# A hand-synchronised, software-pipelined kernel for two transformer layers: causal attention with a split-bf16 score path, followed by a token-shift gated FFN, on all five engines

A Trainium2 kernel in raw Bass, reviewed for correctness before it was run.

## The reference

~~~python
import numpy as np
import jax
import jax.numpy as jnp
def _softmax(x, axis=-1):
    return jax.nn.softmax(x, axis=axis)
def _gelu(x):
    return jax.nn.gelu(x, approximate=True)
def _silu(x):
    return jax.nn.silu(x)
def _sigmoid(x):
    return jax.nn.sigmoid(x)
def _layernorm(x, axis=-1, eps=1e-05):
    m = jnp.mean(x, axis=axis, keepdims=True)
    v = jnp.var(x, axis=axis, keepdims=True)
    return (x - m) / jnp.sqrt(v + eps)
def _scatter_add(tgt, idx, src, axis=0):
    return tgt.at[idx].add(src)
def _segment_sum(src, seg, n):
    return jax.ops.segment_sum(src, seg, n)
kernel_name = 'mk_hybrid_d1_jaxref_r8_423da1'
def setup_inputs(seed: int=0):
    np.random.seed(seed)
    _w = jnp.asarray
    def _L0_attn_a_setup():
        import jax, jax.numpy as jnp
        import numpy as np
        import math
        D_MODEL = 128
        NUM_HEADS = 16
        D_HEAD = D_MODEL // NUM_HEADS
        BATCH = 4
        SEQ = 256
        def _trunc_normal(key, shape, sd):
            return sd * jax.random.truncated_normal(key, -3.0, 3.0, shape, dtype=jnp.float32)
        key = jax.random.key(seed)
        kx, kq, kk, kv, ko = jax.random.split(key, 5)
        sd = (2.0 / (NUM_HEADS * D_HEAD + D_MODEL)) ** 0.5
        x = jax.random.normal(kx, (BATCH, SEQ, D_MODEL), dtype=jnp.float32)
        WQ = _trunc_normal(kq, (NUM_HEADS, D_HEAD, D_MODEL), sd)
        WK = _trunc_normal(kk, (NUM_HEADS, D_HEAD, D_MODEL), sd)
        WV = _trunc_normal(kv, (NUM_HEADS, D_HEAD, D_MODEL), sd)
        WO = _trunc_normal(ko, (NUM_HEADS, D_MODEL, D_HEAD), sd)
        return {'x': x, 'WQ': WQ, 'WK': WK, 'WV': WV, 'WO': WO}
    _L0_attn_a_in = _L0_attn_a_setup()
    def _L0_attn_b_setup():
        import jax, jax.numpy as jnp
        import numpy as np
        B, S, E, H = (2, 256, 128, 16)
        D = E // H
        def _rope(x):
            s, d = (x.shape[-2], x.shape[-1])
            inv_freq = 1.0 / 10000.0 ** (jnp.arange(0, d, 2, dtype=jnp.float32) / d)
            freqs = jnp.arange(s, dtype=jnp.float32)[:, None] * inv_freq[None, :]
            cos, sin = (jnp.cos(freqs), jnp.sin(freqs))
            x1, x2 = (x[..., 0::2], x[..., 1::2])
            o1 = x1 * cos - x2 * sin
            o2 = x2 * cos + x1 * sin
            return jnp.stack([o1, o2], axis=-1).reshape(x.shape)
        key = jax.random.key(seed)
        kx, kq, kk, kv, ko = jax.random.split(key, 5)
        std = 1.0 / np.sqrt(E)
        return {'x': jax.random.normal(kx, (B, S, E), dtype=jnp.float32), 'W_q': jax.random.normal(kq, (E, E), dtype=jnp.float32) * std, 'W_k': jax.random.normal(kk, (E, E), dtype=jnp.float32) * std, 'W_v': jax.random.normal(kv, (E, E), dtype=jnp.float32) * std, 'W_o': jax.random.normal(ko, (E, E), dtype=jnp.float32) * std}
    _L0_attn_b_in = _L0_attn_b_setup()
    def _L0_ffn_setup():
        import jax, jax.numpy as jnp
        import numpy as np
        DIM = 128
        def _reference_tuple_inner(x, W_r, W_k, W_v, mu_r, mu_k):
            B, T, C = x.shape
            x_prev = jnp.concatenate([jnp.zeros((B, 1, C), x.dtype), x[:, :-1, :]], axis=1)
            xr = mu_r * x + (1.0 - mu_r) * x_prev
            xk = mu_k * x + (1.0 - mu_k) * x_prev
            r = jax.nn.sigmoid(jnp.einsum('btc,dc->btd', xr, W_r))
            k = jnp.einsum('btc,dc->btd', xk, W_k)
            k_act = jnp.square(jax.nn.relu(k))
            out = r * jnp.einsum('btc,dc->btd', k_act, W_v)
            new_state = x[:, -1, :]
            return (out, new_state)
        key = jax.random.key(seed)
        ks = jax.random.split(key, 6)
        B, T, C = (8, 256, DIM)
        x = jax.random.normal(ks[0], (B, T, C), dtype=jnp.float32)
        s = 1.0 / np.sqrt(C)
        W_r = jax.random.uniform(ks[1], (C, C), jnp.float32, -s, s)
        W_k = jax.random.uniform(ks[2], (C, C), jnp.float32, -s, s)
        W_v = jax.random.uniform(ks[3], (C, C), jnp.float32, -s, s)
        mu_r = jax.random.uniform(ks[4], (C,), jnp.float32)
        mu_k = jax.random.uniform(ks[5], (C,), jnp.float32)
        return {'x': x, 'W_r': W_r, 'W_k': W_k, 'W_v': W_v, 'mu_r': mu_r, 'mu_k': mu_k}
    _L0_ffn_in = _L0_ffn_setup()
    _d = {'L0_attn_a_x': _L0_attn_a_in['x'], 'L0_attn_a_WQ': _L0_attn_a_in['WQ'], 'L0_attn_a_WK': _L0_attn_a_in['WK'], 'L0_attn_a_WV': _L0_attn_a_in['WV'], 'L0_attn_a_WO': _L0_attn_a_in['WO'], 'L0_attn_b_W_q': _L0_attn_b_in['W_q'], 'L0_attn_b_W_k': _L0_attn_b_in['W_k'], 'L0_attn_b_W_v': _L0_attn_b_in['W_v'], 'L0_attn_b_W_o': _L0_attn_b_in['W_o'], 'L0_ffn_W_r': _L0_ffn_in['W_r'], 'L0_ffn_W_k': _L0_ffn_in['W_k'], 'L0_ffn_W_v': _L0_ffn_in['W_v'], 'L0_ffn_mu_r': _L0_ffn_in['mu_r'], 'L0_ffn_mu_k': _L0_ffn_in['mu_k']}
    _x0 = _d['L0_attn_a_x']
    _d['L0_attn_a_x'] = jax.random.normal(jax.random.fold_in(jax.random.key(seed), 1), (8, 512, 128), dtype=_x0.dtype)
    del _x0
    return _d
def reference(L0_attn_a_x, L0_attn_a_WQ, L0_attn_a_WK, L0_attn_a_WV, L0_attn_a_WO, L0_attn_b_W_q, L0_attn_b_W_k, L0_attn_b_W_v, L0_attn_b_W_o, L0_ffn_W_r, L0_ffn_W_k, L0_ffn_W_v, L0_ffn_mu_r, L0_ffn_mu_k):
    def _L0_attn_a_ref(x, WQ, WK, WV, WO):
        import jax, jax.numpy as jnp
        import numpy as np
        import math
        D_MODEL = 128
        NUM_HEADS = 16
        D_HEAD = D_MODEL // NUM_HEADS
        BATCH = 4
        SEQ = 256
        def _trunc_normal(key, shape, sd):
            return sd * jax.random.truncated_normal(key, -3.0, 3.0, shape, dtype=jnp.float32)
        Q = jnp.einsum('bsd,hkd->bhsk', x, WQ)
        K = jnp.einsum('bsd,hkd->bhsk', x, WK)
        V = jnp.einsum('bsd,hkd->bhsk', x, WV)
        d_k = Q.shape[-1]
        scores = jnp.einsum('bhqd,bhkd->bhqk', Q, K) / math.sqrt(d_k)
        seq_len = x.shape[-2]
        causal = jnp.tril(jnp.ones((seq_len, seq_len), dtype=bool))
        scores = jnp.where(causal, scores, -jnp.inf)
        probs = jax.nn.softmax(scores, axis=-1)
        attn = jnp.einsum('bhqk,bhkv->bhqv', probs, V)
        return jnp.einsum('bhsv,hdv->bsd', attn, WO)
    def _L0_attn_b_ref(x, W_q, W_k, W_v, W_o):
        import jax, jax.numpy as jnp
        import numpy as np
        B, S, E, H = (2, 256, 128, 16)
        D = E // H
        def _rope(x):
            s, d = (x.shape[-2], x.shape[-1])
            inv_freq = 1.0 / 10000.0 ** (jnp.arange(0, d, 2, dtype=jnp.float32) / d)
            freqs = jnp.arange(s, dtype=jnp.float32)[:, None] * inv_freq[None, :]
            cos, sin = (jnp.cos(freqs), jnp.sin(freqs))
            x1, x2 = (x[..., 0::2], x[..., 1::2])
            o1 = x1 * cos - x2 * sin
            o2 = x2 * cos + x1 * sin
            return jnp.stack([o1, o2], axis=-1).reshape(x.shape)
        b, s, e = x.shape
        h, d = (H, e // H)
        q = (x @ W_q.T).reshape(b, s, h, d).transpose(0, 2, 1, 3)
        k = (x @ W_k.T).reshape(b, s, h, d).transpose(0, 2, 1, 3)
        v = (x @ W_v.T).reshape(b, s, h, d).transpose(0, 2, 1, 3)
        q = _rope(q)
        k = _rope(k)
        attn_scale = 1.0 / np.sqrt(e)
        scores = jnp.einsum('bhsd,bhtd->bhst', q, k) * attn_scale
        causal = jnp.triu(jnp.ones((s, s), dtype=bool), k=1)
        scores = jnp.where(causal, -jnp.inf, scores)
        probs = jax.nn.softmax(scores, axis=-1)
        out = jnp.einsum('bhst,bhtd->bhsd', probs, v)
        out = out.transpose(0, 2, 1, 3).reshape(b, s, e)
        return out @ W_o.T
    def _L0_ffn_ref(x, W_r, W_k, W_v, mu_r, mu_k):
        import jax, jax.numpy as jnp
        import numpy as np
        DIM = 128
        def _reference_tuple_inner(x, W_r, W_k, W_v, mu_r, mu_k):
            B, T, C = x.shape
            x_prev = jnp.concatenate([jnp.zeros((B, 1, C), x.dtype), x[:, :-1, :]], axis=1)
            xr = mu_r * x + (1.0 - mu_r) * x_prev
            xk = mu_k * x + (1.0 - mu_k) * x_prev
            r = jax.nn.sigmoid(jnp.einsum('btc,dc->btd', xr, W_r))
            k = jnp.einsum('btc,dc->btd', xk, W_k)
            k_act = jnp.square(jax.nn.relu(k))
            out = r * jnp.einsum('btc,dc->btd', k_act, W_v)
            new_state = x[:, -1, :]
            return (out, new_state)
        return _reference_tuple_inner(x, W_r, W_k, W_v, mu_r, mu_k)[0]
    x = L0_attn_a_x
    x = x + _L0_attn_a_ref(_layernorm(x, axis=-1), L0_attn_a_WQ, L0_attn_a_WK, L0_attn_a_WV, L0_attn_a_WO)
    x = x + _L0_ffn_ref(_layernorm(x, axis=-1), L0_ffn_W_r, L0_ffn_W_k, L0_ffn_W_v, L0_ffn_mu_r, L0_ffn_mu_k)
    x = x + _L0_attn_b_ref(_layernorm(x, axis=-1), L0_attn_b_W_q, L0_attn_b_W_k, L0_attn_b_W_v, L0_attn_b_W_o)
    x = x + _L0_ffn_ref(_layernorm(x, axis=-1), L0_ffn_W_r, L0_ffn_W_k, L0_ffn_W_v, L0_ffn_mu_r, L0_ffn_mu_k)
    return x
_drawn_inputs = setup_inputs
def setup_inputs(seed=0):
    import zlib
    import numpy as np
    out = dict(_drawn_inputs(seed))
    spreads = {}
    factors = {'L0_ffn_mu_r': 3.243}
    for name, (base, spread) in spreads.items():
        noise = np.random.default_rng([zlib.crc32(name.encode()), seed]).standard_normal(out[name].shape)
        drawn = base * np.exp(spread * noise) if base else spread * noise
        out[name] = jnp.asarray(drawn.astype(out[name].dtype))
    for name, factor in factors.items():
        out[name] = (out[name] * factor).astype(out[name].dtype)
    return out
~~~

## The kernel

A first version; none has passed the check yet.

The kernel treats two layers of eight sequences as sixteen units and runs them through one pipelined body, with static prologue and epilogue bodies around an engine-level loop. Scores are formed as six products of three bf16 parts. One pass finds the causal row maximum. A second pass rebuilds the transposed scores with the negated maximum carried in three extra contraction rows, so the exponential needs no bias. A ones column in `v_aug` gives the row sums, and a single shared PSUM bank serves all projections and transposes in a fixed round order. Cumulative semaphores, with register-valued waits inside the loop, order the engines.

~~~python
from contextlib import ExitStack
import concourse.bass as bass
from concourse import mybir
F32 = mybir.dt.float32
BF16 = mybir.dt.bfloat16
ALU = mybir.AluOpType
ACT = mybir.ActivationFunctionType
AX = mybir.AxisListType
P = 128
BATCH, SEQ, DM = 8, 512, 128
HEADS, DH = 16, 8
LAYERS = 2
UNITS = LAYERS * BATCH
TILES = SEQ // P
GROUPS, GH = 4, 4
SLOTS = GROUPS
PARTS = 3
Q_TERMS = [0, 0, 0, 1, 1, 2]
K_TERMS = [0, 1, 2, 0, 1, 0]
TERM_ROWS = DH * len(Q_TERMS)
AUG_ROWS = TERM_ROWS + PARTS
HALF = 64
OW = 32
SPREADS = GH * (2 * len(Q_TERMS) - sum(q == k for q, k in zip(Q_TERMS, K_TERMS)))
EPS = 1e-5
MASKED = -3.0e38
P1_UNITS = 11
P2_UNITS = 6
P1_LIST = [(0, [0, 2, 1, 3]), (1, [0, 2]), (1, [1, 3])] + [(2, [j]) for j in range(4)] + [(3, [j]) for j in range(4)]
P2_LIST = [(0, [0]), (0, [1]), (1, [0]), (1, [1]), (2, [0, 1]), (3, [0, 1])]
P2_UP_TO = [2, 4, 5, 6]
P_OFF = [0, 512, 896, 1152]
P_LEN = 1280
P2_AT = {0: 0, 2: 1, 4: 2, 6: 3, 8: 4, 9: 5}
PV_AT = {1: 0, 3: 1, 5: 2, 7: 3}
ROUNDS = [
    [(0, "attn_t", -2, 0), (2, "max_t", -1, 3), (4, "oproj", -2, 0), (7, "xn_t", 1, 0)],
    [(1, "max_t", 0, 0), (3, "qproj", 1, 0), (5, "kproj", 1, 0), (8, "fx_t", -2, 0)],
    [(1, "max_t", 0, 1), (5, "fk", -2, 0), (7, "fr", -2, 0)],
    [(0, "onat", -1, 0), (1, "max_t", 0, 2), (3, "onat", -1, 1), (4, "onat", -1, 2), (5, "onat", -1, 3),
     (7, "fv", -2, 0), (9, "vproj", 1, 0)],
]
PER_UNIT = {"attn_t": 1, "max_t": 4, "oproj": 1, "xn_t": 1, "qproj": 1, "kproj": 1, "fx_t": 1, "fk": 1,
            "fr": 1, "onat": 4, "fv": 1, "vproj": 1}
FIRST_BODY, LOOP_FROM, LOOP_TO, LAST_BODY = -1, 2, UNITS - 1, UNITS + 1
def active(v):
    return not isinstance(v, int) or 0 <= v < UNITS
def layer_of(v):
    return v // BATCH if isinstance(v, int) else (v >> 3).with_bounds(min_val=0, max_val=LAYERS - 1)
def max_group(u, s):
    return (u, s - 1) if s >= 1 else (u - 1, 3)
def pass2_group(u, s):
    return (u, s - 2) if s >= 2 else (u - 1, s + 2)
def pv_group(u, s):
    return (u, 0) if s == 3 else (u - 1, s + 1)
def build(nc, x_d, w_d, wf_d, mu_d, rope_d, out_d):
    with ExitStack() as ctx:
        def sb(name, shape, dt=F32):
            return ctx.enter_context(nc.sbuf_tensor(name, shape, dt))
        def ps(name, shape):
            return ctx.enter_context(nc.psum_tensor(name, shape, F32))
        def sem(name):
            return ctx.enter_context(nc.semaphore(name))
        x_sb = sb("x_sb", [P, UNITS * SEQ])
        w_all = sb("w_all", [P, LAYERS * 4 * DM])
        w_qkv = sb("w_qkv", [P, 3 * DM])
        w_o = sb("w_o", [P, DM])
        w_ffn = sb("w_ffn", [P, 3 * DM])
        mu = sb("mu", [P, 2])
        rope = sb("rope", [P, LAYERS * 2 * 2 * SEQ])
        ident = sb("ident", [P, P])
        ident_b = sb("ident_b", [P, P], BF16)
        causal = sb("causal", [P, GH * P], BF16)
        eps_t = sb("eps_t", [P, TILES])
        mhalf = sb("mhalf", [P, TILES])
        bn = [sb(f"bn{i}", [P, TILES, 6]) for i in range(2)]
        mv = [sb(f"mv{i}", [P, TILES, 2]) for i in range(2)]
        ve = [sb(f"ve{i}", [P, TILES]) for i in range(2)]
        rstd = [sb(f"rstd{i}", [P, TILES]) for i in range(2)]
        xn = [sb(f"xn{i}", [P, SEQ]) for i in range(2)]
        xn_t = sb("xn_t", [P, SEQ])
        qk = sb("qk", [P, 2 * SEQ])
        qk_sw = sb("qk_sw", [P, 2 * SEQ])
        qk_rot = sb("qk_rot", [P, 2 * SEQ])
        qk_rest = sb("qk_rest", [P, 2 * SEQ])
        parts = sb("parts", [P, PARTS, 2, SEQ], BF16)
        aug = sb("aug", [P, 2, HEADS // 2, SEQ], BF16)
        v_nat = sb("v_nat", [P, TILES, HEADS, DH])
        v_aug = sb("v_aug", [P, TILES, HEADS, OW])
        nmax = [sb(f"nmax{i}", [P, TILES, 2, 2]) for i in range(2)]
        nmax_r = sb("nmax_r", [P, TILES, 2, 2])
        nmax_p = sb("nmax_p", [P, TILES, 2, 2, PARTS], BF16)
        nmax_t = sb("nmax_t", [2 * PARTS * 2, SEQ], BF16)
        probs = [sb(f"probs{i}", [P, GH, P_LEN]) for i in range(2)]
        o_t = sb("o_t", [P, GROUPS, SEQ])
        rsum = sb("rsum", [P, TILES, HEADS])
        attn = sb("attn", [P, TILES, HEADS, DH])
        attn_t = sb("attn_t", [P, SEQ])
        x_mid = sb("x_mid", [P, SEQ])
        fx = sb("fx", [P, 1 + SEQ])
        fd = sb("fd", [P, SEQ])
        f_xk = sb("f_xk", [P, SEQ])
        f_xr = sb("f_xr", [P, SEQ])
        k_relu = sb("k_relu", [P, SEQ])
        k_sq = sb("k_sq", [P, SEQ])
        gate = sb("gate", [P, SEQ])
        gate1 = sb("gate1", [P, SEQ])
        gated = sb("gated", [P, SEQ])
        p1 = ps("p1", [P, 2, 512])
        p2 = [ps(f"p2_{i}", [P, 2, 512]) for i in range(2)]
        pv = ps("pv", [P, 512])
        shared = ps("shared", [P, 512])
        shared_b = shared[:, :].bitcast(BF16)
        x_in = [sem(f"x_in{i}") for i in range(3)]
        const_in = sem("const_in")
        setup = sem("setup")
        x_ready = sem("x_ready")
        w_in, wo_in, swap_in = sem("w_in"), sem("wo_in"), sem("swap_in")
        aug_in = [sem(f"aug_in{g}") for g in range(GROUPS)]
        max_in = [sem(f"max_in{g}") for g in range(GROUPS)]
        made = {n: sem(f"made_{n}") for n in PER_UNIT}
        taken = {n: sem(f"taken_{n}") for n in PER_UNIT}
        ln_stat = [sem(f"ln_stat{i}") for i in range(2)]
        ln_mv = [sem(f"ln_mv{i}") for i in range(2)]
        ln_ve = [sem(f"ln_ve{i}") for i in range(2)]
        ln_rstd = [sem(f"ln_rstd{i}") for i in range(2)]
        ln_done = [sem(f"ln_done{i}") for i in range(2)]
        rope_c, rope_s, rope_done = sem("rope_c"), sem("rope_s"), sem("rope_done")
        part0, rest0, part1, part2 = sem("part0"), sem("rest0"), sem("part1"), sem("part2")
        v_copied = sem("v_copied")
        p1_full, p1_max = sem("p1_full"), sem("p1_max")
        max_p = sem("max_p")
        p2_full, exp_done, mask_done = sem("p2_full"), sem("exp_done"), sem("mask_done")
        pv_full, o_out = sem("pv_full"), sem("o_out")
        rsum_done = sem("rsum_done")
        f_diff, f_xk_done, f_xr_done, sq_done = sem("f_diff"), sem("f_xk_done"), sem("f_xr_done"), sem("sq_done")
        gate_done, gated_done = sem("gate_done"), sem("gated_done")
        out_done = sem("out_done")
        SETUP = 12
        block = ctx.enter_context(nc.Block())
        def wait(eng, s, value):
            if isinstance(value, int):
                if value > 0:
                    eng.wait_ge(s, value)
                return
            reg = eng.snap(eng.to_reg(value))
            eng.wait_ge(setup, SETUP)
            eng.wait_ge(s, reg)
        def bank_before(u, s, step):
            order = [(ss, st, n, du, k) for ss in range(SLOTS) for st, n, du, k in ROUNDS[ss]]
            at = [(ss, st) for ss, st, *_ in order].index((s, step))
            for back in range(1, 3 * len(order)):
                i = at - back
                body = i // len(order)
                _, _, n, du, k = order[i % len(order)]
                v = u + (body + du)
                if isinstance(v, int) and v < 0 and u + body < FIRST_BODY:
                    return None
                if active(v):
                    return taken[n], v * PER_UNIT[n] + (k + 1)
            return None
        def run(eng, body):
            for u in range(FIRST_BODY, LOOP_FROM):
                body(u)
            with eng.Fori(LOOP_FROM, LOOP_TO) as u:
                body(u)
            for u in range(LOOP_TO, LAST_BODY + 1):
                body(u)
        @block.sync
        def _(sp):
            sp.dma_start(w_all[:, :], w_d).then_inc(const_in, 16)
            xr = x_d.rearrange("b (t p) d -> b p t d", p=P)
            def load_x(b, s):
                sp.dma_start(x_sb[:, b * SEQ:(b + 1) * SEQ].rearrange("p (t d) -> p t d", d=DM), xr[b]).then_inc(s, 16)
            load_x(0, x_in[0])
            load_x(1, x_in[1])
            sp.dma_start(rope[:, :], rope_d).then_inc(const_in, 16)
            sp.dma_start(w_ffn[:, :], wf_d).then_inc(const_in, 16)
            sp.dma_start(mu[:, :], mu_d).then_inc(const_in, 16)
            sp.wait_ge(const_in, 64)
            for b in range(2, BATCH):
                load_x(b, x_in[2])
            sp.wait_ge(setup, SETUP)
            def load_w(v):
                if not active(v):
                    return
                wait(sp, made["vproj"], v)
                layer = layer_of(v)
                sp.dma_start(w_qkv[:, :], w_all[:, bass.ds(layer * (4 * DM), 3 * DM)]).then_inc(w_in, 16)
            def load_wo(v):
                if not active(v):
                    return
                wait(sp, made["oproj"], v)
                layer = layer_of(v)
                sp.dma_start(w_o[:, :], w_all[:, bass.ds(layer * (4 * DM) + 3 * DM, DM)]).then_inc(wo_in, 16)
            def swap(v):
                if not active(v):
                    return
                wait(sp, taken["qproj"], v + 1)
                wait(sp, taken["kproj"], v + 1)
                wait(sp, rope_s, v)
                for k in range(2):
                    sp.dma_start(qk_sw[k:P:2, :], qk[1 - k:P:2, :]).then_inc(swap_in, 16)
            def spread(v, g):
                if not active(v):
                    return
                wait(sp, part0, v + 1)
                wait(sp, part1, v + 1)
                wait(sp, part2, v + 1)
                wait(sp, p2_full, (v - 1) * (P2_UNITS * GROUPS) + P2_UNITS * (g + 1))
                for j in range(GH):
                    src = slice((GH * g + j) * DH, (GH * g + j + 1) * DH)
                    pair = 2 * g + j // 2
                    for t, (qp, kp) in enumerate(zip(Q_TERMS, K_TERMS)):
                        row = HALF * (j % 2) + DH * t
                        if qp == kp:
                            sp.dma_start(aug[row:row + DH, :, pair, :], parts[src, qp, :, :]).then_inc(aug_in[g], 16)
                        else:
                            sp.dma_start(aug[row:row + DH, 0, pair, :], parts[src, qp, 0, :]).then_inc(aug_in[g], 16)
                            sp.dma_start(aug[row:row + DH, 1, pair, :], parts[src, kp, 1, :]).then_inc(aug_in[g], 16)
            def put_max(v, g):
                if not active(v):
                    return
                wait(sp, taken["max_t"], v * 4 + (g + 1))
                for par in range(2):
                    row = HALF * par + TERM_ROWS
                    for jj in range(2):
                        src = nmax_t[6 * par + 3 * jj:6 * par + 3 * jj + PARTS, :]
                        sp.dma_start(aug[row:row + PARTS, 0, 2 * g + jj, :], src).then_inc(max_in[g], 16)
            def body(u):
                load_w(u + 1)
                spread(u, 1)
                put_max(u - 1, 3)
                spread(u, 2)
                put_max(u, 0)
                swap(u + 1)
                spread(u, 3)
                put_max(u, 1)
                load_wo(u - 1)
                put_max(u, 2)
                spread(u + 1, 0)
            run(sp, body)
            orr = out_d.rearrange("b (t p) d -> b p t d", p=P)
            for b in range(BATCH):
                sp.wait_ge(x_ready, 2 * BATCH + b + 1)
                sp.dma_start(orr[b], x_sb[:, b * SEQ:(b + 1) * SEQ].rearrange("p (t d) -> p t d", d=DM)).then_inc(out_done, 16)
            sp.wait_ge(out_done, 16 * BATCH)
        @block.tensor
        def _(pe):
            pe.wait_ge(setup, SETUP)
            pe.wait_ge(const_in, 64)
            def pass1(u, g, i):
                if not active(u):
                    return
                if i == 0:
                    wait(pe, aug_in[g], (u + 1) * (16 * SPREADS))
                n = GROUPS * P1_UNITS
                wait(pe, p1_max, u * n + (P1_UNITS * g + i - 1))
                bank = (P1_UNITS * g + i) % 2
                qt, heads = P1_LIST[i]
                length = (qt + 1) * P
                out = p1[:, bank, 0:len(heads) * length].rearrange("p (h k) -> p h k", h=len(heads))
                pe.matmul(out[:, :, qt * P:length], ident_b[:, :],
                          causal[:, 0:len(heads) * P].rearrange("p (h k) -> p h k", h=len(heads)),
                          start=True, stop=False, skip_group_check=True)
                for n_, j in enumerate(heads):
                    row, pair = HALF * (j % 2), 2 * g + j // 2
                    last = pe.matmul(out[:, n_, :], aug[row:row + TERM_ROWS, 0, pair, qt * P:(qt + 1) * P],
                                     aug[row:row + TERM_ROWS, 1, pair, 0:length],
                                     start=False, stop=True, skip_group_check=True)
                last.then_inc(p1_full, 1)
            def pass2(v, g, i):
                if not active(v):
                    return
                if i == 0:
                    wait(pe, max_in[g], (v + 1) * (16 * 4))
                n = GROUPS * P2_UNITS
                wait(pe, exp_done, v * n + (P2_UNITS * g + i - 1))
                kt, pairs = P2_LIST[i]
                width = SEQ - kt * P
                for m, jj in enumerate(pairs):
                    for par in range(2):
                        row, pair = HALF * par, 2 * g + jj
                        last = pe.matmul(p2[i % 2][:, par, m * width:(m + 1) * width],
                                         aug[row:row + AUG_ROWS, 1, pair, kt * P:(kt + 1) * P],
                                         aug[row:row + AUG_ROWS, 0, pair, kt * P:SEQ], start=True, stop=True)
                last.then_inc(p2_full, 1)
            def times_v(v, g, kt):
                if not active(v):
                    return
                if kt == 0:
                    wait(pe, v_copied, v * 4 + (g + 1))
                    wait(pe, o_out, v * 4 + g)
                wait(pe, mask_done, v * 16 + (4 * g + kt + 1))
                for j in range(GH):
                    last = pe.matmul(pv[OW * j:OW * (j + 1), kt * P:SEQ], v_aug[:, kt, GH * g + j, :],
                                     probs[g % 2][:, j, P_OFF[kt]:P_OFF[kt] + SEQ - kt * P],
                                     start=(kt == 0), stop=(kt == TILES - 1), tile_position=(0, OW * j))
                if kt == TILES - 1:
                    last.then_inc(pv_full, 1)
            def tile_t(i):
                return slice(i * P, (i + 1) * P)
            def shared_round(u, s, step, name, dv, k):
                v = u + dv
                if not active(v):
                    return
                before = bank_before(u, s, step)
                if before:
                    wait(pe, *before)
                if name == "xn_t":
                    wait(pe, ln_done[0], v + 1)
                    for t in range(TILES):
                        last = pe.transpose(shared[:, tile_t(t)], xn[0][:, tile_t(t)], ident[:, :])
                elif name in ("qproj", "kproj"):
                    wait(pe, taken["xn_t"], v + 1)
                    wait(pe, w_in, (v + 1) * 16)
                    w = 0 if name == "qproj" else 1
                    last = pe.matmul(shared[:, :], w_qkv[:, tile_t(w)], xn_t[:, :], start=True, stop=True)
                elif name == "vproj":
                    for t in range(TILES):
                        last = pe.matmul(shared[:, tile_t(t)], xn_t[:, tile_t(t)], w_qkv[:, tile_t(2)], start=True, stop=True)
                elif name == "max_t":
                    wait(pe, max_p, v * 16 + (4 * k + 4))
                    for t in range(TILES):
                        last = pe.transpose(shared_b[0:4 * PARTS, tile_t(t)],
                                            nmax_p[:, t, :, :, :].rearrange("p a b k -> p (a b k)"), ident_b[:, :])
                elif name == "onat":
                    wait(pe, o_out, v * 4 + 4)
                    for g in range(GROUPS):
                        last = pe.transpose(shared[:, tile_t(g)], o_t[:, g, tile_t(k)], ident[:, :])
                elif name == "attn_t":
                    for t in range(TILES):
                        last = pe.transpose(shared[:, tile_t(t)], attn[:, t, :, :].rearrange("p h d -> p (h d)"), ident[:, :])
                elif name == "oproj":
                    wait(pe, taken["attn_t"], v + 1)
                    wait(pe, wo_in, (v + 1) * 16)
                    for t in range(TILES):
                        last = pe.matmul(shared[:, tile_t(t)], attn_t[:, tile_t(t)], w_o[:, :], start=True, stop=True)
                elif name == "fx_t":
                    wait(pe, ln_done[1], v + 1)
                    for t in range(TILES):
                        last = pe.transpose(shared[:, tile_t(t)], xn[1][:, tile_t(t)], ident[:, :])
                elif name == "fk":
                    wait(pe, f_xk_done, v + 1)
                    last = pe.matmul(shared[:, :], w_ffn[:, tile_t(1)], f_xk[:, :], start=True, stop=True)
                elif name == "fr":
                    wait(pe, f_xr_done, v + 1)
                    for t in range(TILES):
                        last = pe.matmul(shared[:, tile_t(t)], f_xr[:, tile_t(t)], w_ffn[:, tile_t(0)], start=True, stop=True)
                elif name == "fv":
                    wait(pe, sq_done, v + 1)
                    for t in range(TILES):
                        last = pe.matmul(shared[:, tile_t(t)], k_sq[:, tile_t(t)], w_ffn[:, tile_t(2)], start=True, stop=True)
                last.then_inc(made[name], 1)
            def body(u):
                for s in range(SLOTS):
                    for i in range(P1_UNITS):
                        pass1(u, s, i)
                        if i in P2_AT:
                            pass2(*pass2_group(u, s), P2_AT[i])
                        if i in PV_AT:
                            times_v(*pv_group(u, s), PV_AT[i])
                        for step, name, dv, k in ROUNDS[s]:
                            if step == i:
                                shared_round(u, s, step, name, dv, k)
            run(pe, body)
        @block.scalar
        def _(act):
            act.wait_ge(setup, SETUP)
            def exps(v, g, i):
                if not active(v):
                    return
                if i == 0:
                    wait(act, pv_full, v * 4 + (g - 1))
                wait(act, p2_full, v * (GROUPS * P2_UNITS) + (P2_UNITS * g + i + 1))
                kt, pairs = P2_LIST[i]
                width = SEQ - kt * P
                if len(pairs) == 1:
                    src = p2[i % 2][:, :, 0:width]
                    dst = probs[g % 2][:, 2 * pairs[0]:2 * pairs[0] + 2, P_OFF[kt]:P_OFF[kt] + width]
                else:
                    src = p2[i % 2][:, :, 0:2 * width].rearrange("p par (jj q) -> p par jj q", jj=2)
                    dst = probs[g % 2][:, :, P_OFF[kt]:P_OFF[kt] + width].rearrange("p (jj par) q -> p par jj q", par=2)
                act.activation(dst, src, ACT.Exp).then_inc(exp_done, 1)
            def out_copy(v, g):
                if not active(v):
                    return
                wait(act, made["onat"], v * 4)
                wait(act, pv_full, v * 4 + (g + 1))
                act.copy(o_t[:, g, :], pv[:, :]).then_inc(o_out, 1)
            def take(v, name, k):
                if not active(v) or name in ("onat", "oproj", "fv"):
                    return
                if name == "xn_t":
                    wait(act, made["vproj"], v)
                    wait(act, made["xn_t"], v + 1)
                    act.copy(xn_t[:, :], shared[:, :]).then_inc(taken[name], 1)
                elif name in ("qproj", "kproj"):
                    side = 0 if name == "qproj" else 1
                    wait(act, swap_in, v * 32)
                    wait(act, rope_c, v)
                    wait(act, made[name], v + 1)
                    act.copy(qk[:, side * SEQ:(side + 1) * SEQ], shared[:, :]).then_inc(taken[name], 1)
                elif name == "vproj":
                    wait(act, v_copied, v * 4)
                    wait(act, made[name], v + 1)
                    act.copy(v_nat[:, :, :, :].rearrange("p t h d -> p (t h d)"), shared[:, :]).then_inc(taken[name], 1)
                elif name == "max_t":
                    w, k0 = (v, k - 1) if k else (v - 1, 3)
                    if active(w):
                        wait(act, max_in[k0], (w + 1) * (16 * 4))
                    wait(act, made[name], v * 4 + (k + 1))
                    act.copy(nmax_t[:, :], shared_b[0:4 * PARTS, 0:SEQ]).then_inc(taken[name], 1)
                elif name == "attn_t":
                    wait(act, made["oproj"], v)
                    wait(act, made[name], v + 1)
                    act.copy(attn_t[:, :], shared[:, :]).then_inc(taken[name], 1)
                elif name == "fx_t":
                    wait(act, f_xk_done, v)
                    wait(act, f_xr_done, v)
                    wait(act, made[name], v + 1)
                    act.copy(fx[:, 1:1 + SEQ], shared[:, :]).then_inc(taken[name], 1)
                elif name == "fk":
                    wait(act, sq_done, v)
                    wait(act, made[name], v + 1)
                    act.activation(k_relu[:, :], shared[:, :], ACT.Relu).then_inc(taken[name], 1)
                elif name == "fr":
                    wait(act, gate_done, v)
                    wait(act, made[name], v + 1)
                    act.activation(gate[:, :], shared[:, :], ACT.Tanh, scale=0.5).then_inc(taken[name], 1)
            def body(u):
                for s in range(SLOTS):
                    for i in range(P1_UNITS):
                        if i in P2_AT:
                            exps(*pass2_group(u, s), P2_AT[i])
                        for step, name, dv, k in ROUNDS[s]:
                            if step == i:
                                take(u + dv, name, k)
                        if i == 7:
                            out_copy(*pv_group(u, s))
            run(act, body)
        @block.vector
        def _(dve):
            dve.memset(v_aug[:, :, :, :], 1.0).then_inc(setup, 1)
            dve.memset(aug[:, :, :, :], 1.0).then_inc(setup, 1)
            dve.memset(fx[:, 0:1], 0.0).then_inc(setup, 1)
            dve.memset(eps_t[:, :], EPS).then_inc(setup, 1)
            dve.memset(mhalf[:, :], -0.5).then_inc(setup, 1)
            dve.wait_ge(x_in[0], 16)
            dve.sem_inc(x_ready, BATCH)
            dve.wait_ge(setup, SETUP)
            def x_at(v):
                if isinstance(v, int):
                    return x_sb[:, (v % UNITS) * SEQ:(v % UNITS + 1) * SEQ]
                return x_sb[:, bass.ds((v % UNITS) * SEQ, SEQ)]
            def row_max(u, g, i):
                if not active(u):
                    return
                if i == 0:
                    w, g0 = (u, g - 2) if g >= 2 else (u - 1, g + 2)
                    if active(w):
                        wait(dve, max_p, w * 16 + (4 * g0 + 3))
                wait(dve, p1_full, u * (GROUPS * P1_UNITS) + (P1_UNITS * g + i + 1))
                qt, heads = P1_LIST[i]
                length = (qt + 1) * P
                src = p1[:, (P1_UNITS * g + i) % 2, 0:len(heads) * length].rearrange("p (h k) -> p h k", h=len(heads))
                jj, par = heads[0] // 2, heads[0] % 2
                if len(heads) == 4:
                    dst = nmax[g % 2][:, qt, :, :].rearrange("p a b -> p (a b)")
                elif len(heads) == 2:
                    dst = nmax[g % 2][:, qt, par, :]
                else:
                    dst = nmax[g % 2][:, qt, par, jj:jj + 1]
                dve.tensor_reduce(dst, src, AX.X, ALU.max, negate=True).then_inc(p1_max, 1)
            def stats(v, which, x):
                if not active(v):
                    return
                for t in range(TILES):
                    last = dve.bn_stats(bn[which][:, t, :], x[:, t * P:(t + 1) * P])
                last.then_inc(ln_stat[which], 1)
                wait(dve, ln_stat[which], v + 1)
                for t in range(TILES):
                    last = dve.bn_aggr(mv[which][:, t, :], bn[which][:, t, :])
                last.then_inc(ln_mv[which], 1)
            def normalise(v, which, x):
                if not active(v):
                    return
                wait(dve, ln_rstd[which], v + 1)
                wait(dve, made["xn_t" if which == 0 else "fx_t"], v)
                for t in range(TILES):
                    last = dve.tensor_scalar(xn[which][:, t * P:(t + 1) * P], x[:, t * P:(t + 1) * P],
                                             mv[which][:, t, 0:1], rstd[which][:, t:t + 1], ALU.subtract, ALU.mult)
                last.then_inc(ln_done[which], 1)
            def first_stats(v):
                if not active(v):
                    return
                if isinstance(v, int) and v < 3:
                    dve.wait_ge(x_in[v], 16 if v < 2 else 16 * (BATCH - 2))
                wait(dve, x_ready, v + 1)
                stats(v, 0, x_at(v))
            def cast_part(v, k):
                if not active(v):
                    return
                if k == 0:
                    wait(dve, aug_in[3], v * (16 * SPREADS))
                    wait(dve, rope_done, v + 1)
                    dve.tensor_copy(parts[:, 0, :, :].rearrange("p a n -> p (a n)"), qk_rot[:, :]).then_inc(part0, 1)
                else:
                    wait(dve, rest0, v + 1)
                    dve.tensor_copy(parts[:, 1, :, :].rearrange("p a n -> p (a n)"), qk_rest[:, :]).then_inc(part1, 1)
            def divide(v, k):
                if not active(v):
                    return
                if k == 0:
                    wait(dve, made["attn_t"], v)
                wait(dve, made["onat"], v * 4 + (k + 1))
                o = shared[:, :].rearrange("p (h c) -> p h c", c=OW)
                dve.reciprocal(rsum[:, k, :], o[:, :, DH]).then_inc(rsum_done, 1)
                wait(dve, rsum_done, v * 4 + (k + 1))
                dve.tensor_tensor(attn[:, k, :, :], o[:, :, 0:DH],
                                  rsum[:, k, :].unsqueeze(2).broadcast_to([P, HEADS, DH]), ALU.mult)\
                    .then_inc(taken["onat"], 1)
            def add_attn(v):
                if not active(v):
                    return
                wait(dve, made["oproj"], v + 1)
                wait(dve, x_ready, v + BATCH)
                dve.tensor_tensor(x_mid[:, :], shared[:, :], x_at(v), ALU.add).then_inc(taken["oproj"], 1)
            def mix(v, k):
                if not active(v):
                    return
                dst, done, reader = ((f_xr, f_xr_done, "fr"), (f_xk, f_xk_done, "fk"))[k]
                wait(dve, made[reader], v)
                wait(dve, f_diff, v + 1)
                dve.scalar_tensor_tensor(out=dst[:, :], in0=fd[:, :], scalar=mu[:, k:k + 1], in1=fx[:, 0:SEQ],
                                         op0=ALU.mult, op1=ALU.add).then_inc(done, 1)
            def finish(v):
                if not active(v):
                    return
                wait(dve, taken["fr"], v + 1)
                dve.tensor_scalar(gate1[:, :], gate[:, :], 0.5, 0.5, ALU.mult, ALU.add).then_inc(gate_done, 1)
                wait(dve, gate_done, v + 1)
                wait(dve, made["fv"], v + 1)
                dve.tensor_tensor(gated[:, :], shared[:, :], gate1[:, :], ALU.mult).then_inc(taken["fv"], 1)
                wait(dve, taken["fv"], v + 1)
                dve.tensor_tensor(x_at(v + BATCH), gated[:, :], x_mid[:, :], ALU.add).then_inc(x_ready, 1)
            def body(u):
                for s in range(SLOTS):
                    for i in range(P1_UNITS):
                        row_max(u, s, i)
                        if s == 0:
                            if i == 1:
                                first_stats(u + 1)
                            if i == 3 and active(u + 1):
                                normalise(u + 1, 0, x_at(u + 1))
                            if i == 5:
                                add_attn(u - 2)
                            if i == 6 and active(u - 2):
                                wait(dve, taken["oproj"], (u - 2) + 1)
                                stats(u - 2, 1, x_mid)
                            if i == 9:
                                normalise(u - 2, 1, x_mid)
                        if s == 2:
                            if i == 1:
                                mix(u - 2, 1)
                            if i == 3:
                                mix(u - 2, 0)
                            if i == 7:
                                cast_part(u + 1, 0)
                        if s == 3:
                            if i == 2:
                                cast_part(u + 1, 1)
                            for step, name, dv, k in ROUNDS[s]:
                                if step == i and name == "onat":
                                    divide(u + dv, k)
                            if i == 8:
                                finish(u - 2)
            run(dve, body)
        @block.gpsimd
        def _(pool):
            pool.memset(ident[:, :], 0.0).then_inc(setup, 1)
            pool.memset(ident_b[:, :], 0.0).then_inc(setup, 1)
            pool.memset(causal[:, :], 0.0).then_inc(setup, 1)
            pool.wait_ge(setup, 8)
            pool.affine_select(out=ident[:, :], in_=ident[:, :], compare_op=ALU.not_equal, fill=1.0, base=0,
                               pattern=[[-1, P]], channel_multiplier=1).then_inc(setup, 1)
            pool.affine_select(out=ident_b[:, :], in_=ident_b[:, :], compare_op=ALU.not_equal, fill=1.0, base=0,
                               pattern=[[-1, P]], channel_multiplier=1).then_inc(setup, 1)
            pool.affine_select(out=causal[:, :].rearrange("p (h k) -> p h k", h=GH),
                               in_=causal[:, :].rearrange("p (h k) -> p h k", h=GH), compare_op=ALU.is_ge,
                               fill=MASKED, base=0, pattern=[[0, GH], [-1, P]], channel_multiplier=1)\
                .then_inc(setup, 1)
            pool.wait_ge(const_in, 64)
            pool.sem_inc(setup, 1)
            pool.wait_ge(setup, SETUP)
            def copy(out, in_):
                return pool.tensor_copy(out, in_)
            def split_max(v, g):
                if not active(v):
                    return
                src, at = nmax[g % 2], v * 16 + 4 * g
                w, g0 = (v, g - 1) if g else (v - 1, 3)
                if active(w):
                    wait(pool, made["max_t"], w * 4 + (g0 + 1))
                wait(pool, p1_max, v * (GROUPS * P1_UNITS) + P1_UNITS * (g + 1))
                copy(nmax_p[:, :, :, :, 0], src[:, :, :, :]).then_inc(max_p, 1)
                wait(pool, max_p, at + 1)
                pool.tensor_tensor(nmax_r[:, :, :, :], src[:, :, :, :], nmax_p[:, :, :, :, 0], ALU.subtract).then_inc(max_p, 1)
                wait(pool, max_p, at + 2)
                copy(nmax_p[:, :, :, :, 1], nmax_r[:, :, :, :]).then_inc(max_p, 1)
                wait(pool, max_p, at + 3)
                pool.tensor_tensor(nmax_p[:, :, :, :, 2], nmax_r[:, :, :, :], nmax_p[:, :, :, :, 1], ALU.subtract)\
                    .then_inc(max_p, 1)
            def mask(v, g, kt):
                if not active(v):
                    return
                wait(pool, exp_done, v * (GROUPS * P2_UNITS) + (P2_UNITS * g + P2_UP_TO[kt]))
                blk = probs[g % 2][:, :, P_OFF[kt]:P_OFF[kt] + P]
                pool.affine_select(out=blk, in_=blk, compare_op=ALU.is_ge, fill=0.0, base=0,
                                   pattern=[[0, GH], [1, P]], channel_multiplier=-1).then_inc(mask_done, 1)
            def place_v(v, g):
                if not active(v):
                    return
                wait(pool, taken["vproj"], v + 1)
                wait(pool, pv_full, (v - 1) * 4 + (g + 1))
                copy(v_aug[:, :, GH * g:GH * (g + 1), 0:DH], v_nat[:, :, GH * g:GH * (g + 1), :]).then_inc(v_copied, 1)
            def inv_std(v, which):
                if not active(v):
                    return
                wait(pool, ln_done[which], v)
                wait(pool, ln_mv[which], v + 1)
                pool.tensor_tensor(ve[which][:, :], mv[which][:, :, 1], eps_t[:, :], ALU.add).then_inc(ln_ve[which], 1)
                wait(pool, ln_ve[which], v + 1)
                pool.tensor_tensor(rstd[which][:, :], ve[which][:, :], mhalf[:, :], ALU.pow).then_inc(ln_rstd[which], 1)
            def table(v, k):
                layer = layer_of(v)
                return rope[:, bass.ds(layer * (4 * SEQ) + k * 2 * SEQ, 2 * SEQ)]
            def rotate(v, step):
                if not active(v):
                    return
                if step == 0:
                    wait(pool, part2, v)
                    wait(pool, part0, v)
                    wait(pool, taken["qproj"], v + 1)
                    wait(pool, taken["kproj"], v + 1)
                    pool.tensor_tensor(qk_rot[:, :], qk[:, :], table(v, 0), ALU.mult).then_inc(rope_c, 1)
                elif step == 1:
                    wait(pool, swap_in, (v + 1) * 32)
                    pool.tensor_tensor(qk_rest[:, :], qk_sw[:, :], table(v, 1), ALU.mult).then_inc(rope_s, 1)
                else:
                    wait(pool, rope_c, v + 1)
                    wait(pool, rope_s, v + 1)
                    pool.tensor_tensor(qk_rot[:, :], qk_rot[:, :], qk_rest[:, :], ALU.add).then_inc(rope_done, 1)
            def rest(v, k):
                if not active(v):
                    return
                p = parts[:, k, :, :].rearrange("p a n -> p (a n)")
                if k == 0:
                    wait(pool, rope_done, v + 1)
                    wait(pool, part0, v + 1)
                    pool.tensor_tensor(qk_rest[:, :], qk_rot[:, :], p, ALU.subtract).then_inc(rest0, 1)
                else:
                    wait(pool, rest0, v + 1)
                    wait(pool, part1, v + 1)
                    pool.tensor_tensor(parts[:, 2, :, :].rearrange("p a n -> p (a n)"), qk_rest[:, :], p,
                                       ALU.subtract).then_inc(part2, 1)
            def shift_diff(v):
                if not active(v):
                    return
                wait(pool, f_xk_done, v)
                wait(pool, f_xr_done, v)
                wait(pool, taken["fx_t"], v + 1)
                pool.tensor_tensor(fd[:, :], fx[:, 1:1 + SEQ], fx[:, 0:SEQ], ALU.subtract).then_inc(f_diff, 1)
            def square(v):
                if not active(v):
                    return
                wait(pool, made["fv"], v)
                wait(pool, taken["fk"], v + 1)
                pool.tensor_tensor(k_sq[:, :], k_relu[:, :], k_relu[:, :], ALU.mult).then_inc(sq_done, 1)
            def body(u):
                for s in range(SLOTS):
                    for i in range(P1_UNITS):
                        if i == 0:
                            split_max(*max_group(u, s))
                        if i == 1:
                            place_v(u, s)
                        if i in (3, 7, 9, 10):
                            mask(*pass2_group(u, s), (3, 7, 9, 10).index(i))
                        if s == 0:
                            if i == 2:
                                inv_std(u + 1, 0)
                            if i == 8:
                                inv_std(u - 2, 1)
                        if s == 1:
                            if i == 6:
                                rotate(u + 1, 0)
                            if i == 9:
                                shift_diff(u - 2)
                        if s == 2:
                            if i == 2:
                                rotate(u + 1, 1)
                            if i == 4:
                                rotate(u + 1, 2)
                            if i == 8:
                                square(u - 2)
                            if i == 10:
                                rest(u + 1, 0)
                        if s == 3:
                            if i == 4:
                                rest(u + 1, 1)
            run(pool, body)
def kernel(**inputs):
    import numpy as np
    import concourse.bacc as bacc
    from concourse.bass_utils import run_bass_kernel_spmd
    a = {k: np.asarray(v) for k, v in inputs.items()}
    def cols(*mats):
        return np.ascontiguousarray(np.concatenate(mats, axis=1))
    def per_head(w):
        return w.reshape(DM, DM).T
    w = cols(per_head(a["L0_attn_a_WQ"]), per_head(a["L0_attn_a_WK"]), per_head(a["L0_attn_a_WV"]),
             a["L0_attn_a_WO"].transpose(0, 2, 1).reshape(DM, DM),
             a["L0_attn_b_W_q"].T, a["L0_attn_b_W_k"].T, a["L0_attn_b_W_v"].T, a["L0_attn_b_W_o"].T)
    wf = cols(a["L0_ffn_W_r"].T, a["L0_ffn_W_k"].T, a["L0_ffn_W_v"].T)
    mu = np.ascontiguousarray(np.stack([a["L0_ffn_mu_r"], a["L0_ffn_mu_k"]], axis=1))
    inv_freq = (1.0 / 10000.0 ** (np.arange(0, DH, 2, dtype=np.float32) / np.float32(DH))).astype(np.float32)
    angle = (np.arange(SEQ, dtype=np.float32)[:, None] * inv_freq[None, :]).astype(np.float32)
    d = np.arange(P) % DH
    cos = np.cos(angle.astype(np.float64)).T[d // 2]
    sin = np.sin(angle.astype(np.float64)).T[d // 2] * np.where(d % 2 == 0, -1.0, 1.0)[:, None]
    tables = []
    for c, s, scale in ((np.ones_like(cos), np.zeros_like(sin), DH ** -0.5), (cos, sin, DM ** -0.5)):
        tables += [c * scale, c, s * scale, s]
    rope = np.concatenate(tables, axis=1).astype(np.float32)
    arrays = {"x": np.ascontiguousarray(a["L0_attn_a_x"]), "w": w, "wf": wf, "mu": mu, "rope": rope}
    nc = bacc.Bacc("TRN2", target_bir_lowering=False, num_devices=1)
    args = [nc.dram_tensor(f"in_{n}", arr.shape, mybir.dt.from_np(arr.dtype), kind="ExternalInput").ap()
            for n, arr in arrays.items()]
    out = nc.dram_tensor("out", (BATCH, SEQ, DM), F32, kind="ExternalOutput").ap()
    build(nc, *args, out)
    r = run_bass_kernel_spmd(nc, [{f"in_{n}": arr for n, arr in arrays.items()}], core_ids=[0])
    return r.results[0]["out"]
~~~

## The check

The check is the build for the chip, then a run in the instruction-level simulator with its race detector on. The run must end, and the outputs must be finite and agree with the reference within bounds. The ways it can end:

A. it passes
B. a data race: two accesses to the same memory (SBUF, PSUM or DRAM) that nothing orders, a PSUM bank conflict among them
C. a semaphore race: a wait that different increments can meet, or an increment or clear that is not ordered with a wait and can change what the wait sees
D. deadlock or hang: instructions wait on each other for ever, whether the build finds the cycle, the simulator stops, or the run times out
E. NaN or inf turns up in an output or on the way
F. wrong values: finite, but they differ from the reference by more than the check allows
G. a read of memory that was never written or still holds another tile's data, or an access out of bounds
H. the build refuses the kernel: no space, an operand or instruction that the hardware rules do not allow, or a check of the builder such as low-precision accumulation
I. the chip stops the program with an error

## The review, before the run

**Space.** SBUF comes to about 185 KiB per partition; `x_sb` (32 KiB) and `probs` (40 KiB) are the largest. PSUM is exactly eight banks: `p1` 2, `p2` 4, `pv` 1, `shared` 1. About 75 semaphores are used.

**Setup.** DVE adds 5 and Pool adds 3, so `wait_ge(setup, 8)` needs all eight. Three selects and one `sem_inc` make 12. `mu`, `rope` and `w_ffn` are covered, because Pool's last increment follows `const_in` 64.

**Score banks.** `p1` index n waits for `p1_max >= n-1`, so the reader of n-2 is done. 44 units per body is even, so parity holds across bodies. `p2` does the same with `exp_done` and 24 units. `pv` restarts only after `o_out >= v*4+g`.

**Shared bank.** `bank_before` returns the previous active round's `taken`. At u=2 in the loop, the predecessor of `attn_t` is `vproj` with v=u, which is active. In body -1 it returns None for the first active round, `xn_t`. `attn_t` has no wait of its own on `attn`, but a round after `onat` 3 (or `attn_t` itself) waits for `taken["onat"]`.

**aug.** `spread(v,g)` waits for `p2_full` of (v-1,g). `SPREADS` is 40, so `aug_in` rises by 640 per unit and each wait needs all forty DMAs. `put_max` touches rows 48–50 and 112–114 only. The k-side rows keep the memset 1.0.

**parts.** `cast_part` waits only for `aug_in[3]`. Groups 0–2 are covered because DVE has already waited for `p1_full` of slot 2, which follows PE's waits on `aug_in[0..2]`.

**probs.** `exps` at i=0 waits for `pv_full >= v*4+g-1`, which is PV of group g-2. `P2_UP_TO` [2,4,5,6] matches `P2_LIST`.

**nmax, nmax_p, nmax_t.** These are guarded by `max_p`, `made["max_t"]` and `max_in[k0]` respectively.

**Same-engine hazards.** `ln_stat`, `rsum_done`, `gate_done`, `taken["fv"]`, `rope_c`/`rope_s` and each `max_p` step are waited on. `x_mid` and `gated` reuse is closed by `x_ready >= v+8`.

**Deadlock.** The SP order was followed through a body. `spread(u,2)` needs pass 2 of slot 0, `put_max(u,0)` needs slot 1, and `spread(u+1,0)` needs `rest(u+1,1)` in slot 3. Each producer is earlier than its consumer, and no cycle appeared. Bodies 15–17 drain units 13, 14 and 15, and output waits `17+b` match `finish(8+b)`. In the loop v stays in 0..15, so no register wait goes negative.

**Values.**
- Head j maps to pair 2g+j//2 and row 64·(j%2) everywhere; `nmax` order [par, jj] matches heads [0,2,1,3].
- Rope signs, both score scales, weight transposes, the token shift and the tanh sigmoid agree with the reference.
- `MASKED` is finite in bf16.
- Exponentials above the diagonal stay finite and are then zeroed by `mask`.

**Written bits.** In pass 1 the mask matmul's `start=True` clears the whole bank. The score matmul then adds on the diagonal block and overwrites elsewhere, as the Trainium skill's PSUM page describes. PV opens 512 columns and closes on the last 128, per column quadrant. The values are right, but a strict group check could object, since `skip_group_check` is absent there.

**Least trusted place.** `P1_LIST` entry `(0, [0, 2, 1, 3])` puts heads at rows 0 and 64 into one `p1` bank with nothing between heads 2 and 1. The PSUM page says different row tiles writing one bank and quadrant can collide on the chip. Every other unit keeps one parity per bank, and pass 2 gives each parity its own bank. The columns are disjoint and both writes are PE writes in program order. A detector that treats PE as one ordered engine will accept them; one that models row tiles will not.

**Other residue.** `ALU.pow` on Pool, mixed-dtype Pool operations and register pressure from many `snap` calls cannot be settled from the text.

Chances: A 45%, B 20%, C 5%, D 6%, E 2%, F 7%, G 3%, H 10%, I 2%.

Forecast: A

## The result

The version failed with a data race.

~~~text
PsumBankConflict: PSUM bank conflict (core 0): PE WRITE(p1) and the earlier PE WRITE(p1) both use PSUM bank 0, partitions 0-31, and nothing orders them: the earlier instruction is PE instruction #13 and engine PE is only synchronized with PE instructions through #6. PSUM collision: two Tensor Engine matmuls from different row tiles (stationary operands at SBUF partitions 0 and 64, tiling mode 64x128) write the same PSUM bank quadrant (partitions 0-127 and 0-127) without ordering. The PE array runs different row tiles of one tiling mode concurrently; on trn2 this is NRT error 1004 (PSUM_COLLISION) at 4 or more fp32 columns per matmul and silently wrong sums at 1-2 columns. Order the two with a semaphore wait, or put them on different banks. (neuron-cc's scheduler fences such pairs, in a pass concourse does not run; Tile serializes the accesses to each PSUM bank.)
Prior Instruction I-1051 :  PE Matmult out=[dt.float32@p1_set+128:[[1024, 128], [1, 128]]] in=[dt.bfloat16@aug_set+4608:[[8192, 48], [1, 128]], dt.bfloat16@aug_set+512:[[8192, 48], [1, 128]]] start_tensor_calc=False stop_tensor_calc=True tile_size=(64, 128) tile_position=(0, 0) 
Current Instruction I-1052 :  PE Matmult out=[dt.float32@p1_set+256:[[1024, 128], [1, 128]]] in=[dt.bfloat16@aug_set+528384:[[8192, 48], [1, 128]], dt.bfloat16@aug_set+524288:[[8192, 48], [1, 128]]] start_tensor_calc=False stop_tensor_calc=True tile_size=(64, 128) tile_position=(64, 0) 
~~~

## The repair

A later version passed the same check. Against the failing version:

~~~diff
--- before.py
+++ after.py
@@ -24,9 +24,9 @@
 SPREADS = GH * (2 * len(Q_TERMS) - sum(q == k for q, k in zip(Q_TERMS, K_TERMS)))
 EPS = 1e-5
 MASKED = -3.0e38
-P1_UNITS = 11
+P1_UNITS = 12
 P2_UNITS = 6
-P1_LIST = [(0, [0, 2, 1, 3]), (1, [0, 2]), (1, [1, 3])] + [(2, [j]) for j in range(4)] + [(3, [j]) for j in range(4)]
+P1_LIST = [(0, [0, 2]), (0, [1, 3]), (1, [0, 2]), (1, [1, 3])] + [(2, [j]) for j in range(4)] + [(3, [j]) for j in range(4)]
 P2_LIST = [(0, [0]), (0, [1]), (1, [0]), (1, [1]), (2, [0, 1]), (3, [0, 1])]
 P2_UP_TO = [2, 4, 5, 6]
 P_OFF = [0, 512, 896, 1152]
@@ -465,9 +465,7 @@
                 length = (qt + 1) * P
                 src = p1[:, (P1_UNITS * g + i) % 2, 0:len(heads) * length].rearrange("p (h k) -> p h k", h=len(heads))
                 jj, par = heads[0] // 2, heads[0] % 2
-                if len(heads) == 4:
-                    dst = nmax[g % 2][:, qt, :, :].rearrange("p a b -> p (a b)")
-                elif len(heads) == 2:
+                if len(heads) == 2:
                     dst = nmax[g % 2][:, qt, par, :]
                 else:
                     dst = nmax[g % 2][:, qt, par, jj:jj + 1]
~~~

## Which parts matter

Each of these was run through the same check:

- only the part of the repair at lines 27 to 29 (from `P1_UNITS = 11`) of the failing version: passed the check
- only the part of the repair at lines 468 to 470 (from `if len(heads) == 4:`) of the failing version: was refused by the build ("AssertionError: tensor_reduce output free size mismatch: expected 4 elements per partition for axis=X, but output has 1 elements. Input shape: (128, 4, 128), output shape: (128, 1) /   line 576, in _: run(dve, body) /   line 164, in run: body(u)")

## Why

The fault is in `P1_LIST`, whose first entry is `(0, [0, 2, 1, 3])`, together with the row choice in `pass1`: `row, pair = HALF * (j % 2), 2 * g + j // 2`. Even heads take their stationary operand at SBUF partition 0 and odd heads at partition 64. Their 48 contraction rows run in a 64x128 tile, so the two parities are different row tiles. This one entry sends both parities into a single `p1` bank.

The message can be matched to the code. `aug` holds 8192 elements per partition: 4096 per side and 512 per pair.
- The prior instruction reads `aug_set+4608` (side 1, pair 1) and `aug_set+512` (side 0, pair 1), and writes `p1_set+128`. That is head 2 of group 0 in slot `n_` = 1.
- The current one reads `aug_set+528384`, which is 64·8192 + 4096 (row 64, side 1, pair 0), and writes `p1_set+256`. That is head 1 in slot 2.
- So this is the 2-to-1 step of group 0, unit 0, in bank 0.

The instruction numbers agree with the first active trip, if numbering starts at 1 and each call counts once. Body -1 issues four `xn_t` transposes (#1–4), `qproj` (#5), `kproj` (#6) and four `vproj` matmuls (#7–10). Body 0 opens with the `causal` matmul (#11), head 0 (#12), head 2 (#13) and head 1 (#14).

At that point PE's synchronisation reaches only #6. The wait on `aug_in[0]` leads back through `spread`, the parts and the rotation to `taken["kproj"]`, and so to `kproj`. The `p1_max` wait has the value -1 and is skipped. Nothing is waited on inside the `for n_, j in enumerate(heads)` loop, and only the last matmul carries `then_inc(p1_full, 1)`. Heads 2 and 1 therefore have only program order between them. The detector does not accept that for two row tiles of one tiling mode on one bank and quadrant.

The effective repair is the first hunk. It splits the entry into `(0, [0, 2])` and `(0, [1, 3])` and raises `P1_UNITS` to 12. Each unit now holds one parity. Consecutive units use alternate banks. Before a bank is used again, `wait(pe, p1_max, u * n + (P1_UNITS * g + i - 1))` requires the reduction of the unit two back, which itself waited for that unit's `p1_full`. The two row tiles are thus on different banks, or separated by a semaphore chain. This cures the conflict and does not merely silence the check. 48 units per body is even, so the bank parity still holds across bodies. The run of this hunk alone passed.

`P1_UNITS` had to follow the list. With 11, the loops would skip the last entry, head 3 of query tile 3 (that split is not run).

The second hunk has nothing to do with the race. After the split no entry has four heads, so the `len(heads) == 4` branch is dead. Alone it was refused, because the old four-head unit then falls to the one-column `dst` ("expected 4 elements per partition for axis=X, but output has 1 elements").

The evidence does not show whether a semaphore wait between heads 2 and 1 would also pass (not run). It also does not show what the extra unit costs in time.

## On a chip

Yes, harm is to be expected. The Trainium skill's PSUM page reports that two TensorE writes from different row tiles of one tiling mode into one bank and quadrant raise error 1004 at four or more fp32 columns per matmul, and these write 128 each. No chip run of this kernel is shown.

## The review in hindsight

The review named the cause exactly, the entry `(0, [0, 2, 1, 3])` "with nothing between heads 2 and 1", and then chose A, giving B 20%.

The step that went wrong is what was drawn from "The columns are disjoint and both writes are PE writes in program order." Both statements are true, but neither excuses the pair. The collision goes by bank and quadrant, so disjoint columns do not help. The rule the review had just cited concerns row tiles of the same engine, so program order within PE is the very situation it describes. That rule also leaves the synchronisation to software.

The review then left the result to a guess about the detector: "A detector that treats PE as one ordered engine will accept them". The explicit row-tile rule and the code pointed the other way. The review itself noted that every other pass-1 unit keeps one parity per bank and that pass 2 gives each parity its own bank. A lone exception to a layout kept everywhere else, against a rule with a measured chip error, should have decided the forecast.

The doubt about a strict group check on `pv` came to nothing, since the repaired version passed with those lines unchanged.

## What to carry to other kernels

When small-contraction matmuls are placed at different start partitions, list for each PSUM bank and quadrant which row tiles of one tiling mode write it with neither a semaphore wait on the earlier write's completion nor an explicit drain between them; more than one is a conflict, even on disjoint columns and in program order on one engine. Give each row tile its own bank, or make the second matmul wait on a semaphore that the first increments on completion. When units are packed together to save a step, check whether the packed unit still keeps the bank rule that the unpacked ones kept.
